# A change to a kernel

A Trainium2 kernel in raw Bass. Each change is traced through the code before it is run; then its result is given, and at the end why.

## The inputs

From the reference program:

~~~python
kernel_name = 'mk_gnn_resnorm_d2_gnn_r8_73b5a0'
~~~

The reference program's inputs, by name, type and shape:

~~~text
x: float32 [12500, 128]
src: int32 [200000]
dst: int32 [200000]
L0_gnn_W_heads: float32 [8, 128, 64]
L0_gnn_a_heads: float32 [8, 128]
L0_gnn_gamma_h: float32 [8, 64]
L0_gnn_beta_h: float32 [8, 64]
L0_gnn_W_out: float32 [512, 128]
L0_gnn_a_out: float32 [256]
L0_gnn_gamma_o: float32 [128]
L0_gnn_beta_o: float32 [128]
L0_gnn_W_res: float32 [128, 128]
L0_gnn_b_res: float32 [128]
L1_gnn_Wl0: float32 [128, 128]
L1_gnn_Wr0: float32 [128, 128]
L1_gnn_b0: float32 [128]
L1_gnn_g0: float32 [128]
L1_gnn_be0: float32 [128]
L1_gnn_rm0: float32 [128]
L1_gnn_rv0: float32 [128]
L1_gnn_Wl1: float32 [128, 128]
L1_gnn_Wr1: float32 [128, 128]
L1_gnn_b1: float32 [128]
L1_gnn_g1: float32 [128]
L1_gnn_be1: float32 [128]
L1_gnn_rm1: float32 [128]
L1_gnn_rv1: float32 [128]
~~~

## The kernel

This version passes the check below. Parts that the changes do not touch are left out, as marked.

~~~python
from contextlib import ExitStack
import numpy as np
import concourse.bass as bass
from concourse import mybir
F32 = mybir.dt.float32
I32 = mybir.dt.int32
I16 = mybir.dt.int16
BF16 = mybir.dt.bfloat16
ALU = mybir.AluOpType
ACT = mybir.ActivationFunctionType
AX = mybir.AxisListType.X
ds = bass.ds
N = 12500
E = 200000
D = 128
H = 8
DH = 64
NP_ = 125
NT = N // NP_
TC = 4
CH = TC * NP_
NC = N // CH
EP = 125
ET = E // EP
TH = 8
# ... lines 26 to 32 stand in the diff
WHOLE = NS
SW = SN + WIN
NW = N + WIN
HP = H // 2
NFC = SN // CH
K0 = 2 * H + 1
K1 = 3
# ... lines 40 to 48 left out
    def __init__(self, eng, sem, base=0):
        self.eng, self.sem, self.base, self.k = eng, sem, base, 0
# ... lines 51 to 61 left out
def gnn_kernel(nc, x, src_t, dst_t, dst, W_heads, a_heads, gamma_h, beta_h, W_out, a_out, gamma_o, beta_o,
               W_res, b_res, Wl0, Wr0, b0, g0, be0, rm0, rv0, Wl1, Wr1, b1, g1, be1, rm1, rv1, out):
    ctx = ExitStack()
    with ctx:
        def sb(name, shape, dt=F32):
            return ctx.enter_context(nc.sbuf_tensor(name, shape, dt))
        def psb(name, shape):
            return ctx.enter_context(nc.psum_tensor(name, shape, F32))
        def part(buf, p, at, *dims):
            n = int(np.prod(dims))
            names = "abc"[:len(dims)]
            v = buf[0:p, at:at + n]
            if len(dims) == 1:
                return v
            return v.rearrange(f"p ({' '.join(names)}) -> p {' '.join(names)}", **dict(zip(names, dims)))
        def sem(name):
            return ctx.enter_context(nc.semaphore(name))
        def dram(name, shape, dt=F32):
            return nc.dram_tensor(name, shape, dt).ap()
        t_gat0 = dram("t_gat0", (N, ROW0))
# ... lines 82 to 89 stand in the diff
        y1_d = dram("y1_d", (HP, D, N))
        base_d = dram("base_d", (NV, NPAIR), I32)
        baser_d = dram("baser_d", (NV, NPAIR), I32)
        acc = sb("acc", [128, H * SW])
        den = sb("den", [H, NW])
        acc8 = acc[:, :].rearrange("p (h n) -> p h n", h=H)
        dstf = sb("dstf", [EP, ET], I16)
        dsti = acc[0:EP, 0:ET].bitcast(I32)
        basef = sb("basef", [EP, NV, NPAIR], I16)
        basei = acc[0:EP, 2048:2048 + NV * NPAIR].bitcast(I32)
        baser = sb("baser", [1, NV * NPAIR], I32)
        lohi = sb("lohi", [1, 2 * NS + NV], I32)
# ... lines 102 to 128 stand in the diff
        a_bc = acc[:, 16384:16384 + 2 * H * DH].rearrange("p (h j) -> p h j", h=H)
# ... lines 130 to 136 stand in the diff
        stats = acc[:, H * SW - HP * NC * 6:].rearrange("p (h c k) -> p h c k", h=HP, c=NC)
        mv = sb("mv", [128, HP, 2])
        scl = sb("scl", [128, HP])
        shf = sb("shf", [128, HP])
# ... lines 141 to 154 left out
        nsc = part(acc, NP_, 0, NT, 2 * H)
        nwin = part(acc, NP_, 2048, NT, K0)
        nlr = part(acc, NP_, 4096, NT, H)
        nres = part(acc, NP_, 5120, NT, K0)
        nw3 = acc[0:NP_, 7168:7168 + NT * 3 * K0 // 2].bitcast(BF16).rearrange("p (t k) -> p t k", t=NT)
        pairs_i = acc[0:SB, 8192:8192 + 2 * TH * EP].bitcast(I32)
# ... lines 161 to 171 stand in the diff
        NCAND = 2 * NS + NV
        cand = sb("cand", [SB, NCAND])
        ccol = sb("ccol", [NCAND, 1])
        lh = sb("lh", [1, NCAND])
        xt = part(acc, NP_, 12544, 2, TC, D)
        ht = part(acc, NP_, 12544 + 2 * TC * D, 2, TC, D)
# ... lines 178 to 182 left out
        d8, q8, e8, r8 = (part(acc, H, 12544 + 2 * CH * i, 2, CH) for i in range(4))
        lnst = sb("lnst", [NP_, 2, TC, 6])
        lnmv = sb("lnmv", [NP_, 2, TC, 2])
        lnr = sb("lnr", [NP_, 2, TC])
        psa = psb("psa", [128, 4, 512])
        psc = psb("psc", [128, 4, 512])
# ... lines 189 to 194 stand in the diff
        phase = sem("phase")
        sp_in = sem("sp_in")
        sp_out = sem("sp_out")
# ... lines 198 to 215 left out
        rows_in = [sem(f"rows_in{i}") for i in range(2)]
        adw_in = [sem(f"adw_in{i}") for i in range(2)]
        ohb_ready = sem("ohb_ready")
        oh_ready = sem("oh_ready")
        oht_ps = sem("oht_ps")
        oht_sb = sem("oht_sb")
# ... lines 222 to 227 stand in the diff
        dve_w = sem("dve_w")
        dve_r = sem("dve_r")
        fl_ps = sem("fl_ps")
# ... lines 231 to 240 left out
        n_bn = phase_sems("n_bn", ("in0", "in1", "add", "bound", "expd", "rec", "bc", "row", "stat", "own", "out0", "out1"))
        n_msg = phase_sems("n_msg", ("in0", "in1", "out0", "out1"), ("mps", "row", "msb", "dsb", "used", "stored"))
        n_gn = phase_sems("n_gn", ("in0", "in1", "add", "bound", "expd", "rec", "bc", "own"), ("row",))
# ... lines 244 to 251 left out
        def node_ranges(eng, spec, run, after=None):
            def rounds(s0, v, lo, hi):
                longest = eng.value_load(lohi[0:1, ds(v + 2 * NS, 1)], min_val=1, max_val=N)
                with eng.Fori(0, longest, WIN) as w0:
                    run(s0, v, lo, hi, w0)
            if spec["parts"]:
                with eng.Fori(0, NS) as s:
                    lo = eng.value_load(lohi[0:1, ds(s + NS, 1)], min_val=0, max_val=SB - 1)
                    hi = eng.value_load(lohi[0:1, ds(s, 1)], min_val=1, max_val=SB)
                    rounds(s * SN, s, lo, hi)
                    if after:
                        after(s)
            else:
                rounds(0, WHOLE, 0, SB)
        def halves(eng, lo, hi, nxt, front, main):
            front(lo, 0, True)
            with eng.Fori(lo, hi) as b:
                main(b, 0, lambda: front(b, 1, False))
                eng.reg_mov(nxt, b + 1)
                eng.reg_alu(nxt, nxt, SB - 1, ALU.min)
                ahead = eng.snap(nxt, min_val=0, max_val=SB - 1)
                main(b, 1, lambda: front(ahead, 0, False))
        MAX_ROUNDS = NS * (SN // WIN + 1) + 3 * (N // WIN + 1)
        MAX_BLOCKS = (SB + 1) * MAX_ROUNDS
        MAX_HALVES = 2 * MAX_BLOCKS
        def count(eng, reg, most):
            eng.reg_add(reg, reg, 1)
            return eng.snap(reg, min_val=1, max_val=most)
        def value(eng, reg, most=MAX_HALVES):
            return eng.snap(reg, min_val=1, max_val=most)
        G0 = dict(table=t_gat0, width=ROW0, heads=H, weighted=True, parts=True, window=win0_d, k=K0, cols=SN, count=True)
        G1 = dict(table=t_gat1, width=ROW1, heads=1, weighted=True, parts=False, window=win1_d, k=K1, cols=N, count=True)
        S0 = dict(table=t_sage0, width=D, heads=1, weighted=False, parts=False, cols=N, count=True)
        S1 = dict(table=t_sage1, width=D, heads=1, weighted=False, parts=False, cols=N, count=False)
        def acc_view(spec):
            return acc8 if spec["heads"] == H else acc[:, 0:NW].rearrange("p (h n) -> p h n", h=1)
        def sums(q, h):
            return psa[:, q, 0:h * WIN]
# ... lines 290 to 309 stand in the diff
                eng.wait_ge(S["row"], e + (u + 1 + primed))
                eng.dma_start(rows_of(table, e + u), src[:, u, :, 0:width]).then_inc(S[f"out{u}"], 16)
            def stored(e, u):
                eng.wait_ge(S[f"out{u}"], e * 8 + 16)
                eng.sem_inc(S["stored"], 1)
# ... lines 315 to 325 stand in the diff
                              pattern=[[-1, 128]], channel_multiplier=1).then_inc(cst, 1)
            for r in range(2):
                v = sel[:, :, r * DH:(r + 1) * DH]
                eng.affine_select(out=v, in_=v, compare_op=ALU.not_equal, fill=1.0, base=-r,
                                  pattern=[[-2, HP], [0, DH]], channel_multiplier=1).then_inc(cst, 1)
            eng.iota(iota_w[:, :], pattern=[[1, WIN]], base=0, channel_multiplier=0,
                     allow_small_or_imprecise_dtypes=True).then_inc(cst, 1)
            eng.iota(pidx[:, 0:1], pattern=[[0, 1]], base=1, channel_multiplier=1,
                     allow_small_or_imprecise_dtypes=True).then_inc(cst, 1)
            eng.iota(pidx[:, 1:2], pattern=[[0, 1]], base=SB, channel_multiplier=-1,
                     allow_small_or_imprecise_dtypes=True).then_inc(cst, 1)
            eng.sem_inc(adx_ready, 2)
# ... lines 338 to 343 stand in the diff
                for s_ in S["primed"]:
                    eng.sem_inc(s_, 2)
# ... lines 346 to 374 stand in the diff
            def run(s0, v, lo, hi, w0):
                def front(blk, half, first):
                    if not spec["weighted"]:
                        return
                    f = count(eng, nf, MAX_HALVES)
                    eng.load(bases, baser[0:1, ds(v * NPAIR + blk * (2 * PAIRS) + half * PAIRS, PAIRS)])
                    eng.wait_ge(adx_ready, f + 1 if first else f)
                    for q in range(PAIRS):
# ... lines 383 to 389 stand in the diff
                        eng.reg_add(ni, ni, 1)
                    next_front()
                    eng.reg_mov(nxt[1], blk + 1)
                    eng.reg_alu(nxt[1], nxt[1], SB - 1, ALU.min)
                    eng.wait_ge(rows_in[half], value(eng, nb) * (16 * TH))
                    load_idx(half, eng.snap(nxt[1], min_val=0, max_val=SB - 1))
                eng.reg_add(ni, ni, 1)
                for half in range(2):
                    load_idx(half, lo)
                halves(eng, lo, hi, nxt[0], front, main)
                for half in range(2):
                    eng.wait_ge(idx_in[half], value(eng, ni) * 16)
                eng.sem_inc(alone, 1)
            def after(s):
                eng.wait_ge(rng_done, s + 1)
                eng.dma_start(den0_d[:, ds(s * SN, SN)], den[:, 0:SN]).then_inc(den_out, 16)
                for i in range(NCHUNK):
                    p, ck, u = i % HP, i // HP, i % 2
                    eng.wait_ge(fl_sb, s * NCHUNK + (i + 1 + 2))
                    eng.dma_start(y1_d[p, :, ds(s * SN + ck * CH, CH)], stg[:, u, :]).then_inc(fl_out[u], 16)
                    for k in ([i - 1] if i else []) + ([i] if i == NCHUNK - 1 else []):
                        eng.wait_ge(fl_out[k % 2], s * (16 * NCHUNK // 2) + 16 * (k // 2 + 1))
                        eng.sem_inc(fl_free, 1)
            node_ranges(eng, spec, run, after)
        def sp_node(eng, S, first, second=None):
# ... lines 415 to 423 left out
        def _(eng):
            regs = [eng.alloc_register(f"{n}_sp") for n in ("nb", "ni", "nf")]
            bases = [eng.alloc_register(f"base_sp{q}") for q in range(PAIRS)]
            for r in regs:
                eng.reg_mov(r, 0)
            regs.append([eng.alloc_register(f"nxt_sp{i}") for i in range(2)])
            n_in, n_out = [0], [0]
            def load(dst_, src_, **kw):
                eng.dma_start(dst_, src_, **kw).then_inc(sp_in, 16)
                n_in[0] += 1
# ... lines 434 to 439 stand in the diff
            load(a_bc[:, :, :], a_heads.rearrange("(o h) j -> o h j", o=1).to_broadcast([128, H, 2 * DH]))
            load(woa[:, :, 0:D], W_out.rearrange("(c p) n -> p c n", p=128))
            load(ao_bc[:, :, :], a_out.rearrange("(o r j) -> o r j", o=1, r=2).to_broadcast([128, 2, D]))
# ... lines 443 to 448 left out
            store(base_d.rearrange("v (p q) -> p v q", p=SB), tb_bi[:, :, :])
            store(baser_d.rearrange("v (p q) -> p v q", p=SB), tb_ri[:, :, :])
            eng.wait_ge(sp_out, 16 * n_out[0])
            load(basei, base_d.rearrange("(o v) q -> o (v q)", o=1).to_broadcast([EP, NV * NPAIR]))
            load(baser[:, :], baser_d.rearrange("(o v) q -> o (v q)", o=1))
            eng.wait_ge(sp_in, 16 * n_in[0])
# ... lines 455 to 462 stand in the diff
            phase_end(eng, 2)
            sp_pass(eng, G0, regs, bases)
            eng.wait_ge(den_out, 16 * NS)
            phase_end(eng, 3)
            S = n_bn
            def load_chunk(e, u):
                eng.dma_start(y1[:, u, :, :], chunk(y1_d, (e + u) * CH)).then_inc(S[f"in{u}"], 16)
                eng.dma_start(d8[:, u, :], den0_d[:, ds((e + u) * CH, CH)]).then_inc(S[f"in{u}"], 16)
                eng.dma_start(q8[:, u, :], dsc0_d[:, ds((e + u) * CH, CH)]).then_inc(S[f"in{u}"], 16)
# ... lines 472 to 474 left out
            def chunk_free(e, u):
                eng.wait_ge(S["stat"], e + (u + 1))
                eng.wait_ge(S[f"out{u}"], e * 8 + 16)
                eng.sem_inc(alone, 1)
            by_chunk(eng, load_chunk, store_chunk, chunk_free)
            phase_end(eng, 4)
            def load_again(e, u):
                eng.wait_ge(n_msg["used"], e + (u + 1))
# ... lines 483 to 490 stand in the diff
            sp_pass(eng, G1, regs, bases)
            phase_end(eng, 6)
            load(w_a[:, :], W_res)
            def load_scores(e, u):
                eng.wait_ge(n_gn["row"], e + (u + 1))
                eng.dma_start(q8[0:1, u, :], dsc1_d[:, ds((e + u) * CH, CH)]).then_inc(n_gn[f"in{u}"], 16)
# ... lines 497 to 522 left out
        LOADS_13 = LOADS_10 + 16 * 7
        def act_pass(eng, spec, nf, nm, nxt):
            h = spec["heads"]
# ... lines 526 to 536 stand in the diff
                    u = i % 2
                    eng.wait_ge(fl_ps, s * NCHUNK + (i + 1))
                    eng.wait_ge(fl_free, s * NCHUNK + (i + 1))
                    eng.activation(stg[:, u, :], psa[:, u, 0:CH], ACT.Copy).then_inc(fl_sb, 1)
            node_ranges(eng, spec, lambda s0, v, lo, hi, w0: halves(eng, lo, hi, nxt, front, main), after)
        def act_bound(eng, S, h, loads):
            eng.wait_ge(m_ready, 1 if h == H else 2)
            def add(e, u):
                eng.wait_ge(S[f"in{u}"], e * (8 * loads) + 16 * loads)
                eng.activation(e8[0:h, u, :], q8[0:h, u, :], ACT.Identity, bias=a8[0:h, 0:1]).then_inc(S["add"], 1)
            def exponential(e, u):
                eng.wait_ge(S["bound"], e + (u + 1))
                eng.activation(e8[0:h, u, :], r8[0:h, u, :], ACT.Exp, bias=m8[0:h, 0:1], scale=-1.0).then_inc(S["expd"], 1)
            by_chunk(eng, add, exponential)
        def act_node(eng, S, affine, norm):
            def copies(e, u):
                eng.wait_ge(S["mps"], e + (u + 1))
                cols = acc[:, ds((e + u) * CH, CH)]
# ... lines 555 to 560 left out
                eng.activation(xT[:, u, :], psc[:, u, 0:CH], ACT.Copy).then_inc(S["xsb"], 1)
# ... lines 562 to 567 left out
            eng.activation(ap, ap, ACT.Sqrt).then_inc(sqrt_done, 1)
        @block.scalar
        def _(eng):
# ... lines 571 to 577 stand in the diff
            def copy_x(e, u):
                eng.wait_ge(S["mps"], e + (u + 1))
                eng.wait_ge(S["xps"], e + (u + 1))
                eng.activation(xT[:, u, :], psc[:, u, 0:CH], ACT.Copy).then_inc(S["xsb"], 1)
            def copy_scores(e, u):
                eng.wait_ge(S["mps"], e + (u + 3))
                eng.activation(den[:, ds((e + u) * CH, CH)], psc[0:H, 2 + u, 0:CH], ACT.Copy).then_inc(S["asb"], 1)
# ... lines 585 to 592 left out
            def copy_rows(e, u):
# ... lines 594 to 596 left out
                eng.activation(rowb[:, u, :, 0:D + 2].rearrange("p (a b) k -> p a b k", a=2),
                               psa[0:NP_, 2 * u:2 * u + 2, 0:2 * (D + 2)].rearrange("p a (b k) -> p a b k", b=2),
                               ACT.Copy).then_inc(S["row"], 1)
# ... lines 600 to 615 left out
            phase_end(eng, 13)
            act_node(eng, n_fin[2], False, True)
# ... lines 618 to 624 stand in the diff
                if not spec["weighted"]:
# ... lines 626 to 632 stand in the diff
            def scores(half):
                f = value(eng, nf)
                eng.wait_ge(oht_sb, f)
# ... lines 636 to 670 stand in the diff
            def after(s):
                eng.wait_ge(rng_done, s + 1)
                for i in range(NCHUNK):
                    p, ck, u = i % HP, i // HP, i % 2
                    eng.wait_ge(fl_sb, s * NCHUNK + (i + 1))
                    for r in range(2):
                        last = eng.matmul(psa[:, u, 0:CH], wz[:, 2 * p + r, :],
# ... lines 678 to 684 stand in the diff
            if spread:
                eng.wait_ge(mx_diag, spread)
                eng.matmul(p_adx[:, 0:h], ones[0:h, 0:128], t8[0:h, 0:h], start=True, stop=True).then_inc(mx_bc, 1)
        def pe_transpose(eng, S, tile, loads):
            def stage(e, u):
                eng.wait_ge(S[f"in{u}"], e * (8 * loads) + 16 * loads)
                eng.wait_ge(S["xsb"], e + (u + 1))
                for t in range(TC):
                    last = eng.transpose(psc[:, u, t * NP_:(t + 1) * NP_], tile[:, u, t, :], ident[0:NP_, 0:NP_])
                last.then_inc(S["xps"], 1)
            return stage
        def pe_node(eng, S, tile, loads, left_w, right_w, bias):
            def products(e, u):
# ... lines 698 to 700 left out
                for t in range(TC):
                    o = psa[0:NP_, u, t * D:(t + 1) * D]
                    cols = slice(t * NP_, (t + 1) * NP_)
                    eng.matmul(o, aT[:, u, cols], left_w, start=True, stop=False)
                    eng.matmul(o, xT[:, u, cols], right_w, start=False, stop=False)
                    last = eng.matmul(o, ones[0:1, 0:NP_], bias, start=False, stop=True)
                last.then_inc(S["mps"], 1)
# ... lines 708 to 718 stand in the diff
            eng.matmul(p_adx[0:1, 0:NCAND], ccol[:, 0:1], ident[0:NCAND, 0:NCAND], start=True, stop=True).then_inc(lh_row, 1)
            phase_end(eng, 1)
            S = n_x
            def node_scores(e, u):
# ... lines 723 to 728 left out
                eng.matmul(psc[0:H, 2 + u, 0:CH], wa[:, H:2 * H], xT[:, u, :], start=True, stop=True).then_inc(S["mps"], 1)
# ... lines 730 to 737 left out
            def spread_heads(e, u):
                eng.wait_ge(S["rec"], e + (u + 1))
                for p in range(HP):
                    last = eng.matmul((psa, psc)[u][:, p, 0:CH], sel[:, p, :], r8[:, u, :], start=True, stop=True)
                last.then_inc(S["bc"], 1)
            by_chunk(eng, spread_heads)
            eng.wait_ge(bn_ready, 1)
            for p in range(HP):
                last = eng.matmul(p_den[0:1, 0:D + 2], shf[:, p:p + 1], woa[:, p, :], start=(p == 0), stop=(p == HP - 1))
            last.then_inc(bias_ps, 1)
            phase_end(eng, 4)
            S = n_msg
            def messages(e, u):
                eng.wait_ge(S[f"in{u}"], e * 8 + 16)
                eng.wait_ge(S["row"], e + (u + 1))
                for t in range(TC):
# ... lines 754 to 756 left out
                    last = eng.matmul(o, ones[0:1, 0:NP_], brow[:, :], start=False, stop=True)
                last.then_inc(S["mps"], 1)
# ... lines 759 to 762 left out
                eng.matmul(o, brow[:, D + 1:D + 2], ones[0:1, 0:CH], start=False, stop=True).then_inc(S["used"], 1)
# ... lines 764 to 770 left out
            def spread_row(S):
                def spread(e, u):
                    eng.wait_ge(S["rec"], e + (u + 1))
                    eng.matmul(psa[:, u, 0:CH], ones[0:1, 0:128], r8[0:1, u, :], start=True, stop=True).then_inc(S["bc"], 1)
# ... lines 775 to 791 left out
        class DynLinks:
            def __init__(self, eng, sem_, reg):
                self.eng, self.sem, self.reg, self.k = eng, sem_, reg, 0
                self.base = eng.snap(reg, min_val=0, max_val=16 * MAX_HALVES)
            def __call__(self, ins):
                self.k += 1
                ins.then_inc(self.sem, 1)
                self.eng.wait_ge(self.sem, self.base + self.k)
# ... lines 800 to 806 stand in the diff
                return ap.rearrange("p (q i) -> p q i", i=2)
            def run(s0, v, lo, hi, w0):
                def base_at(blk, half):
                    return ds(v * NPAIR + blk * (2 * PAIRS) + half * PAIRS, PAIRS)
                def front(blk, half, first):
                    f = count(eng, nf, MAX_HALVES)
                    link = DynLinks(eng, dve_w, nl)
                    if first and weighted:
                        eng.wait_ge(adx_ready, f + 1)
                    link(eng.tensor_scalar(cur[:, :], basef_v[:, base_at(blk, half)], roff[:, 0:1], s1col[:, 0:1],
# ... lines 817 to 826 stand in the diff
                        count(eng, nb, MAX_BLOCKS)
                    m = count(eng, nm, MAX_HALVES)
                    if weighted:
                        link = DynLinks(eng, dve_w, nl)
                        eng.wait_ge(adx_ready, value(eng, nf) + 2)
                        eng.wait_ge(rows_in[half], value(eng, nb) * (16 * TH))
                        adx = p_adx[0:EP, 0:TH * (2 * h + 1)].rearrange("p (t k) -> p t k", t=TH)
                        t_, l_, m_, d_ = (a[:, :, 0:h] for a in (s_t, s_l, s_m, s_d))
                        eng.tensor_scalar(pen[:, :], adx[:, :, 2 * h], -1.0, BIG, ALU.add, ALU.mult)
                        link(eng.tensor_tensor(t_, rows[:, half * TH:half * TH + TH, D:D + h], adx[:, :, 0:h], ALU.add))
                        link(eng.scalar_tensor_tensor(l_, t_, SLOPE, t_, ALU.mult, ALU.max))
                        link(eng.tensor_tensor(m_, l_, pen[:, :].unsqueeze(2).to_broadcast([EP, TH, h]), ALU.add))
# ... lines 839 to 869 stand in the diff
            def after(s):
                link = Links(eng, dve_r, s * (NCHUNK + 3))
                link(eng.tensor_scalar(s1col[:, :], s1col[:, :], float(SN), None, ALU.add))
                link(eng.memset(roff[:, :], 0.0))
                eng.sem_inc(rng_done, 1)
# ... lines 875 to 880 left out
                link(eng.memset(den[:, 0:SW], 0.0))
                eng.sem_inc(alone, 1)
# ... lines 883 to 889 stand in the diff
            link = Links(eng, dve_l)
            ts, tt = eng.tensor_scalar, eng.tensor_tensor
            def dve_max(h, src, k, spread):
# ... lines 893 to 896 left out
                if spread:
                    ts(t8[0:h, 0:h], ident[0:h, 0:h], a8[0:h, 0:1], None, ALU.mult).then_inc(mx_diag, 1)
                    eng.wait_ge(mx_bc, spread)
                    link(eng.tensor_copy(amax[:, 0:h], p_adx[:, 0:h]))
            def window_rows(h):
# ... lines 902 to 907 left out
                for r in range(3):
                    link(eng.tensor_copy(nw3[:, :, r * k:(r + 1) * k], rest))
                    if r < 2:
                        link(tt(nres[:, :, 0:k], rest, nw3[:, :, r * k:(r + 1) * k], ALU.subtract))
                        rest = nres[:, :, 0:k]
                eng.sem_inc(win_ready, 1)
            def clear_sums(cols_den):
# ... lines 915 to 921 stand in the diff
            by_pair = pairs_f.rearrange("p (q n) -> p q n", n=2 * EP)
            link(eng.tensor_reduce(gmin[:, :], by_pair, axis=AX, op=ALU.min))
            link(eng.tensor_reduce(gmax[:, :], by_pair, axis=AX, op=ALU.max))
            for v in range(NV):
                s0, s1 = (0, N) if v == WHOLE else (v * SN, (v + 1) * SN)
# ... lines 927 to 933 left out
            eng.sem_inc(tables, 1)
# ... lines 935 to 942 left out
            eng.sem_inc(cand_ready, 1)
            eng.wait_ge(cand_t, 1)
            eng.tensor_reduce(ccol[:, :], p_den[0:NCAND, 0:SB], axis=AX, op=ALU.max).then_inc(lh_col, 1)
            eng.wait_ge(lh_row, 1)
            link(eng.tensor_copy(lh[:, :], p_adx[0:1, 0:NCAND]))
            lo = lh[:, NS:2 * NS]
# ... lines 949 to 971 left out
            def score_rows(e, u):
# ... lines 973 to 977 left out
                eng.tensor_copy(nsc[:, ds((e + u) * TC, TC), :], sc).then_inc(S["msb"], 1)
# ... lines 979 to 987 left out
            eng.sem_inc(m_ready, 1)
            def reciprocals(S, h, dens):
                def bound(e, u):
                    eng.wait_ge(S["add"], e + (u + 1))
                    a = e8[0:h, u, :]
                    eng.scalar_tensor_tensor(r8[0:h, u, :], a, SLOPE, a, ALU.mult, ALU.max).then_inc(S["bound"], 1)
                def inverse(e, u):
# ... lines 995 to 999 left out
                    eng.sem_inc(S["rec"], 1)
                return bound, inverse
            def normalise_heads(e, u):
# ... lines 1003 to 1005 left out
                tt(yv, yv, (psa, psc)[u][:, :, 0:CH], ALU.mult).then_inc(S["row"], 1)
                eng.wait_ge(S["row"], e + (u + 1))
                for p in range(HP):
                    last = eng.bn_stats(stats[:, p, ds(e + u, 1), :].rearrange("p o k -> p (o k)"), y1[:, u, p, :])
                last.then_inc(S["stat"], 1)
# ... lines 1011 to 1014 left out
            def inverse_sqrt(out_, var, eps, k):
                link(ts(out_, var, eps, None, ALU.add))
                eng.sem_inc(sqrt_arg, 1)
# ... lines 1018 to 1029 left out
            eng.sem_inc(bn_ready, 1)
# ... lines 1031 to 1034 left out
            def keep_scores(e, u):
                eng.wait_ge(S["row"], e + (u + 3))
                ts(nsc[:, ds((e + u) * TC, TC), 0:2], rowb[:, u, :, D:D + 2], 1.0, None, ALU.mult).then_inc(S["msb"], 1)
                eng.wait_ge(S["used"], e + (u + 3))
                ts(den[0:1, ds((e + u) * CH, CH)], psc[0:1, u, 0:CH], 1.0, None, ALU.mult).then_inc(S["dsb"], 1)
# ... lines 1040 to 1052 left out
            eng.sem_inc(m_ready, 1)
            def normalise(e, u):
                S = n_gn
                eng.wait_ge(S["bc"], e + (u + 1))
                cols = acc[:, ds((e + u) * CH, CH)]
                tt(cols, cols, psa[:, u, 0:CH], ALU.mult).then_inc(S["row"], 1)
# ... lines 1059 to 1066 left out
            def layer_norm(S):
                def centre(e, u):
# ... lines 1069 to 1073 left out
                    eng.sem_inc(S["msb"], 1)
                    for t in range(TC):
                        last = eng.bn_stats(lnst[:, u, t, :], zt[:, u, t, :])
                    own(last)
                    eng.sem_inc(alone, 1)
                    for t in range(TC):
                        last = eng.bn_aggr(lnmv[:, u, t, :], lnst[:, u, t, :])
                    own(last)
                    own(ts(lnr[:, u, :], lnmv[:, u, :, 1], LN_EPS, None, ALU.add))
                    eng.sem_inc(S["var"], 1)
                def scale(e, u):
# ... lines 1085 to 1087 left out
                    for t in range(TC):
                        z = zt[:, u, t, :]
                        last = ts(z, z, lnmv[:, u, t, 0:1], lnr[:, u, t:t + 1], ALU.subtract, ALU.mult)
                    own(last)
                    eng.sem_inc(S["row"], 1)
# ... lines 1093 to 1099 left out
            def neighbour_means(S, first):
                def inverse(e, u):
# ... lines 1102 to 1109 left out
                    eng.sem_inc(S["rec"], 1)
                def scale(e, u):
                    eng.wait_ge(S["bc"], e + (u + 1))
                    cols = acc[:, ds((e + u) * CH, CH)]
# ... lines 1114 to 1129 left out
            def relu(e, u):
# ... lines 1131 to 1135 left out
                eng.sem_inc(S["msb"], 1)
# ... lines 1137 to 1173 left out
~~~

## The check

Each version is built for the chip and then run in the instruction-level simulator with its race detector on. The run must end, and the outputs must be finite and agree with the reference within bounds. A version can fail by a data race, a semaphore race, a deadlock, NaN or inf, wrong values, a read of memory that it has not written, or a refusal by the build. The simulator fills memory that was never written with NaN and refuses most reads of bytes that still belong to an earlier tile. The race detector takes semaphore waits and drains, with what follows from them, as order. Queue order serves between TensorE's matmuls and transposes, except in the row-tile case below; on another engine it does not order a compute instruction's write after an earlier compute instruction's read, whatever the distance. It also counts as data races, when nothing orders them, two engines on one PSUM bank and 32-partition quadrant, reads included; two matmuls from different row tiles of one tiling mode into one bank and quadrant; and two Pool instructions in which different Q7 cores both read or both write the same 16 partitions, the cores being counted from each operand's start partition. A wait on an engine's compute instruction covers its earlier compute instructions. Most reads of SBUF or PSUM bytes last written under another tensor's name are refused, padding included.

## Change 1, to the kernel above

~~~diff
--- before.py
+++ after.py
@@ -26,7 +26,7 @@
 PAIRS = TH // 2
 SB = ET // (2 * TH)
 NPAIR = ET // 2
-WIN = 24
+WIN = 22
 NS = 5
 SN = N // NS
 NV = NS + 1
@@ -82,8 +82,8 @@
         t_gat1 = dram("t_gat1", (N, ROW1))
         t_sage0 = dram("t_sage0", (N, D))
         t_sage1 = dram("t_sage1", (N, D))
-        win0_d = dram("win0_d", (NW, 3 * K0), BF16)
-        win1_d = dram("win1_d", (NW, 3 * K1), BF16)
+        win0_d = dram("win0_d", (3, NW, K0), BF16)
+        win1_d = dram("win1_d", (3, NW, K1), BF16)
         dsc0_d = dram("dsc0_d", (H, N))
         dsc1_d = dram("dsc1_d", (1, N))
         den0_d = dram("den0_d", (H, N))
@@ -102,27 +102,27 @@
         rows_all = sb("rows", [EP, 2 * TH * ROW0])
         rows = rows_all[:, :].rearrange("p (t k) -> p t k", t=2 * TH)
         idx = sb("idx", [EP, 2 * TH], I32)
-        adw = sb("adw", [WIN, 2, PAIRS, 3 * K0], BF16)
+        adw = sb("adw", [3 * WIN, 2, PAIRS, K0], BF16)
         cur = sb("cur", [EP, PAIRS])
         rel = sb("rel", [EP, TH])
         oh = sb("oh", [EP, 2, TH, WIN])
-        ohb = sb("ohb", [EP, 2, TH, WIN], BF16)
-        oht = sb("oht", [WIN, TH, EP], BF16)
+        ohb = sb("ohb", [EP, 2, TH, 3 * WIN], BF16)
+        oht = sb("oht", [3 * WIN, TH, EP], BF16)
         s_t = sb("s_t", [EP, TH, H])
         s_l = sb("s_l", [EP, TH, H])
         s_m = sb("s_m", [EP, TH, H])
         s_d = sb("s_d", [EP, TH, H])
         pen = sb("pen", [EP, TH])
         smax = sb("smax", [EP, TH, H])
-        wgt = sb("wgt", [EP, TH, H])
-        rhs_all = sb("rhs", [128, TH * H * WIN])
-        rhs = rhs_all[0:EP, :].rearrange("p (t k) -> p t k", t=TH)
+        wgt = sb("wgt", [EP, 2, TH, H])
+        rhs = sb("rhs", [EP, 2, TH, H * WIN])
         s1col = sb("s1col", [EP, 1])
         roff = sb("roff", [EP, 1])
         ident = sb("ident", [128, 128])
         identb = sb("identb", [128, 128], BF16)
         iota_w = sb("iota_w", [EP, WIN])
         ones = sb("ones", [128, CH])
+        zeros = sb("zeros", [128, 128])
         sel = sb("sel", [H, HP, 128])
         w_sb = acc[:, 14400:14400 + H * DH].rearrange("p (h j) -> p h j", h=H)
         wz = sb("wz", [128, H, 128])
@@ -130,7 +130,7 @@
         wa = sb("wa", [128, 2 * H])
         prod = acc[:, 0:HP * D]
         woa = sb("woa", [128, HP, D + 2])
-        wob = sb("wob", [128, HP, D + 2])
+        wob = part(acc, 128, 16768, HP, D + 2)
         ao_bc = acc[:, 17500:17500 + 2 * D].rearrange("p (r j) -> p r j", r=2)
         gh = sb("gh", [128, HP])
         bh = sb("bh", [128, HP])
@@ -161,11 +161,8 @@
         pairs_f = acc[0:SB, 12288:12288 + 2 * TH * EP]
         gmin = sb("gmin", [SB, 2 * PAIRS])
         gmax = sb("gmax", [SB, 2 * PAIRS])
-        tb_b = sb("tb_b", [SB, NV, 2 * PAIRS])
-        tb_r = sb("tb_r", [SB, NV, 2 * PAIRS])
-        tb_e = sb("tb_e", [SB, NV, 2 * PAIRS])
-        tb_bi = sb("tb_bi", [SB, NV, 2 * PAIRS], I32)
-        tb_ri = sb("tb_ri", [SB, NV, 2 * PAIRS], I32)
+        tb_b, tb_r, tb_e, tb_bi, tb_ri = (part(acc, SB, 7168 + i * NV * 2 * PAIRS, NV, 2 * PAIRS) for i in range(5))
+        tb_bi, tb_ri = (t.bitcast(I32) for t in (tb_bi, tb_ri))
         bmn = sb("bmn", [SB, 2])
         tch = sb("tch", [SB, 3])
         pidx = sb("pidx", [SB, 2])
@@ -189,6 +186,7 @@
         p_oht = psc[:, 0, :].bitcast(BF16).rearrange("p (t n) -> p t n", t=TH)
         p_adx = psc[:, 1, :]
         p_den = psc[:, 2, :]
+        p_dens = (psc[:, 2, :], psc[:, 3, :])
         cst = sem("cst")
         cst_l = sem("cst_l")
         alone = sem("alone")
@@ -222,6 +220,7 @@
         adx_ready = sem("adx_ready")
         exp_arg = sem("exp_arg")
         wgt_ready = sem("wgt_ready")
+        den_ps = sem("den_ps")
         rhs_ready = sem("rhs_ready")
         sums_ps = sem("sums_ps")
         sums_used = sem("sums_used")
@@ -290,20 +289,22 @@
         NCHUNK = HP * NFC
         def rows_of(table, c):
             return table[ds(c * CH, CH), :].rearrange("(t p) w -> p t w", p=NP_)
-        def pool_pass(eng, spec, ni, nm):
+        def pool_pass(eng, spec, ni, nk):
             def run(s0, v, lo, hi, w0):
                 with eng.Fori(lo, hi):
                     i = count(eng, ni, MAX_BLOCKS)
                     for half in range(2):
-                        m = count(eng, nm, MAX_HALVES)
+                        k = count(eng, nk, MAX_HALVES)
                         eng.wait_ge(idx_in[half], i * 16)
-                        eng.wait_ge(sums_ps, m * PAIRS)
-                        eng.sem_inc(alone, 1)
                         for j in range(half * TH, half * TH + TH):
+                            if j % 2 == 0:
+                                eng.wait_ge(sums_ps, k * PAIRS + (j % TH // 2 + 1))
+                                eng.sem_inc(alone, 1)
                             eng.indirect_dma_start(rows[:, j, 0:spec["width"]], None, spec["table"],
                                                    bass.IndirectOffsetOnAxis(ap=idx[:, j:j + 1], axis=0)
                                                    ).then_inc(rows_in[half], 16)
                 eng.reg_add(ni, ni, 1)
+                eng.reg_add(nk, nk, 1)
             node_ranges(eng, spec, run)
         def pool_store(eng, S, primed, src, table, width):
             def store(e, u):
@@ -315,11 +316,12 @@
             by_chunk(eng, store, stored)
         @block.gpsimd
         def _(eng):
-            ni, nm = (eng.alloc_register(f"{n}_pool") for n in ("ni", "nm"))
+            ni, nk = (eng.alloc_register(f"{n}_pool") for n in ("ni", "nk"))
             eng.reg_mov(ni, 0)
-            eng.reg_mov(nm, 0)
+            eng.reg_mov(nk, 0)
             link = Links(eng, cst_l)
             eng.memset(ones[:, :], 1.0).then_inc(cst, 1)
+            eng.memset(zeros[:, :], 0.0).then_inc(cst, 1)
             link(eng.memset(ident[:, :], 0.0))
             link(eng.memset(sel[:, :, :], 0.0))
             eng.affine_select(out=ident[:, :], in_=ident[:, :], compare_op=ALU.not_equal, fill=1.0, base=0,
@@ -338,6 +340,7 @@
             eng.sem_inc(sums_ps, 2 * PAIRS)
             eng.sem_inc(sums_used, 2 * PAIRS)
             eng.sem_inc(rhs_ready, PAIRS)
+            eng.sem_inc(den_ps, 1)
             eng.sem_inc(fl_sb, 2)
             eng.sem_inc(fl_free, 2)
             for S in (n_x, n_bn, n_msg, n_gn, *n_fin):
@@ -346,29 +349,29 @@
             phase_end(eng, 1)
             pool_store(eng, n_x, 0, rowb, t_gat0, ROW0)
             phase_end(eng, 2)
-            pool_pass(eng, G0, ni, nm)
+            pool_pass(eng, G0, ni, nk)
             phase_end(eng, 3)
             phase_end(eng, 4)
             pool_store(eng, n_msg, 2, rowb, t_gat1, ROW1)
             phase_end(eng, 5)
-            pool_pass(eng, G1, ni, nm)
+            pool_pass(eng, G1, ni, nk)
             phase_end(eng, 6)
             phase_end(eng, 7)
             pool_store(eng, n_fin[0], 0, zt, t_sage0, D)
             phase_end(eng, 8)
-            pool_pass(eng, S0, ni, nm)
+            pool_pass(eng, S0, ni, nk)
             phase_end(eng, 9)
             phase_end(eng, 10)
             pool_store(eng, n_fin[1], 0, zt, t_sage1, D)
             phase_end(eng, 11)
-            pool_pass(eng, S1, ni, nm)
+            pool_pass(eng, S1, ni, nk)
             phase_end(eng, 12)
             phase_end(eng, 13)
             pool_store(eng, n_fin[2], 0, zt, out, D)
             phase_end(eng, 14)
         def sp_pass(eng, spec, regs, bases):
             nb, ni, nf, nxt = regs
-            k3 = 3 * spec.get("k", 0)
+            k = spec.get("k")
             def load_idx(half, block_):
                 eng.dma_start(idx[:, half * TH:half * TH + TH],
                               src_t[:, ds(block_ * (2 * TH) + half * TH, TH)]).then_inc(idx_in[half], 16)
@@ -383,7 +386,7 @@
                         eng.reg_add(bases[q], bases[q], w0)
                         eng.reg_alu(bases[q], bases[q], spec["cols"], ALU.min)
                         at = eng.snap(bases[q], min_val=0, max_val=spec["cols"])
-                        eng.dma_start(adw[:, half, q, 0:k3], spec["window"][ds(at + s0, WIN), :]).then_inc(adw_in[half], 16)
+                        eng.dma_start(adw[:, half, q, 0:k], spec["window"][:, ds(at + s0, WIN), :]).then_inc(adw_in[half], 16)
                 def main(blk, half, next_front):
                     if half == 0:
                         count(eng, nb, MAX_BLOCKS)
@@ -434,6 +437,10 @@
             def store(dst_, src_):
                 eng.dma_start(dst_, src_).then_inc(sp_out, 16)
                 n_out[0] += 1
+            def store_windows(table, k):
+                for r in range(3):
+                    store(table[r, 0:N, :].rearrange("(t p) c -> p t c", p=NP_), nw3[:, :, r * k:(r + 1) * k])
+                    store(table[r, N:NW, :], nw3[0:WIN, 0, r * k:(r + 1) * k])
             load(pairs_i, dst.rearrange("(p n) -> p n", p=SB))
             load(dsti, dst_t)
             load(w_sb[:, :, :], W_heads.rearrange("h k j -> k h j"))
@@ -455,8 +462,7 @@
             phase_end(eng, 1)
             sp_node(eng, n_x, x)
             eng.wait_ge(win_ready, 1)
-            store(win0_d[0:N, :].rearrange("(t p) c -> p t c", p=NP_), nw3[:, :, :])
-            store(win0_d[N:NW, :], nw3[0:WIN, 0, :])
+            store_windows(win0_d, K0)
             eng.wait_ge(n_x["asb"], NC + 2)
             store(dsc0_d, den[:, 0:N])
             eng.wait_ge(sp_out, 16 * n_out[0])
@@ -483,8 +489,7 @@
                 eng.dma_start(y1[:, u, :, :], chunk(y1_d, (e + u) * CH)).then_inc(n_msg[f"in{u}"], 16)
             by_chunk(eng, load_again)
             eng.wait_ge(win_ready, 2)
-            store(win1_d[0:N, :].rearrange("(t p) c -> p t c", p=NP_), nw3[:, :, 0:3 * K1])
-            store(win1_d[N:NW, :], nw3[0:WIN, 0, 0:3 * K1])
+            store_windows(win1_d, K1)
             store(dsc1_d, den[0:1, 0:N])
             eng.wait_ge(sp_out, 16 * n_out[0])
             phase_end(eng, 5)
@@ -526,11 +531,11 @@
             def front(blk, half, first):
                 f = count(eng, nf, MAX_HALVES)
                 eng.wait_ge(oht_ps, f)
-                eng.activation(oht[:, :, :], p_oht[0:WIN, :, 0:EP], ACT.Copy).then_inc(oht_sb, 1)
+                eng.activation(oht[:, :, :], p_oht[0:3 * WIN, :, 0:EP], ACT.Copy).then_inc(oht_sb, 1)
             def main(blk, half, next_front):
                 m = count(eng, nm, MAX_HALVES)
                 eng.wait_ge(exp_arg, m)
-                eng.activation(wgt[:, :, 0:h], s_d[:, :, 0:h], ACT.Exp).then_inc(wgt_ready, 1)
+                eng.activation(wgt[:, half, :, 0:h], s_d[:, :, 0:h], ACT.Exp).then_inc(wgt_ready, 1)
                 next_front()
             def after(s):
                 for i in range(NCHUNK):
@@ -571,7 +576,7 @@
             nf, nm, nxt = (eng.alloc_register(f"{n}_act") for n in ("nf", "nm", "nxt"))
             eng.reg_mov(nf, 0)
             eng.reg_mov(nm, 0)
-            eng.wait_ge(cst, 7)
+            eng.wait_ge(cst, 8)
             eng.activation(identb[:, :], ident[:, :], ACT.Copy)
             phase_end(eng, 1)
             S = n_x
@@ -618,7 +623,7 @@
             phase_end(eng, 14)
         nwins = []
         def pe_pass(eng, spec, regs):
-            nb, nf, nm, nxt = regs
+            nb, nf, nm, nk, nxt = regs
             h, k = spec["heads"], spec.get("k")
             def front(blk, half, first):
                 count(eng, nf, MAX_HALVES)
@@ -626,7 +631,7 @@
                     return
                 eng.wait_ge(ohb_ready, value(eng, nf))
                 for j in range(TH):
-                    last = eng.transpose(p_oht[0:WIN, j, 0:EP], ohb[:, half, j, :], identb[0:EP, 0:EP])
+                    last = eng.transpose(p_oht[0:3 * WIN, j, 0:EP], ohb[:, half, j, :], identb[0:EP, 0:EP])
                 last.then_inc(oht_ps, 1)
                 if first:
                     scores(half)
@@ -636,35 +641,35 @@
                 count(eng, nwins[half], MAX_HALVES)
                 eng.wait_ge(adw_in[half], value(eng, nwins[half]) * (16 * PAIRS))
                 for j in range(TH):
-                    for r in range(3):
-                        last = eng.matmul(p_adx[0:EP, j * k:(j + 1) * k], oht[:, j, :],
-                                          adw[:, half, j // 2, r * k:(r + 1) * k], start=(r == 0), stop=(r == 2))
+                    last = eng.matmul(p_adx[0:EP, j * k:(j + 1) * k], oht[:, j, :], adw[:, half, j // 2, 0:k],
+                                      start=True, stop=True)
                 last.then_inc(adx_ready, 1)
             def main(blk, half, next_front):
                 if half == 0:
                     count(eng, nb, MAX_BLOCKS)
                 m = count(eng, nm, MAX_HALVES)
-                if not spec["weighted"]:
-                    eng.wait_ge(oh_ready, value(eng, nf))
-                next_front()
+                kk = count(eng, nk, MAX_HALVES)
                 if spec["weighted"]:
                     eng.wait_ge(wgt_ready, m)
-                elif spec["count"]:
-                    eng.wait_ge(sums_used, m * PAIRS + PAIRS)
-                eng.wait_ge(rows_in[half], value(eng, nb) * (16 * TH))
-                for j in range(TH if spec["count"] else 0):
-                    left = wgt[:, j, 0:h] if spec["weighted"] else ones[0:EP, 0:1]
-                    eng.matmul(p_den[0:h, (j // 2) * WIN:(j // 2 + 1) * WIN], left, oh[:, half, j, :],
-                               start=(j % 2 == 0), stop=(j % 2 == 1))
+                else:
+                    eng.wait_ge(oh_ready, value(eng, nf))
+                    eng.wait_ge(rows_in[half], value(eng, nb) * (16 * TH))
+                if spec["count"]:
+                    for j in range(TH):
+                        left = wgt[:, half, j, 0:h] if spec["weighted"] else ones[0:EP, 0:1]
+                        last = eng.matmul(p_dens[half][0:h, (j // 2) * WIN:(j // 2 + 1) * WIN], left,
+                                          oh[:, half, j, :], start=(j % 2 == 0), stop=(j % 2 == 1))
+                    if spec["weighted"]:
+                        last.then_inc(den_ps, 1)
+                next_front()
                 for q in range(PAIRS):
                     if q == PAIRS // 2 and spec["weighted"]:
                         scores(1 - half)
                     if spec["weighted"]:
                         eng.wait_ge(rhs_ready, m * PAIRS + (q + 1))
-                    else:
-                        eng.wait_ge(sums_used, m * PAIRS + (q + 1))
+                    eng.wait_ge(sums_used, kk * PAIRS + (q + 1))
                     for j in (2 * q, 2 * q + 1):
-                        right = rhs[:, j, 0:h * WIN] if spec["weighted"] else oh[:, half, j, :]
+                        right = rhs[:, half, j, 0:h * WIN] if spec["weighted"] else oh[:, half, j, :]
                         last = eng.matmul(sums(q, h), rows[:, half * TH + j, 0:D], right,
                                           start=(j == 2 * q), stop=(j == 2 * q + 1))
                     last.then_inc(sums_ps, 1)
@@ -678,7 +683,16 @@
                                           acc8[:, 2 * p + r, ck * CH:(ck + 1) * CH], start=(r == 0), stop=(r == 1))
                     last.then_inc(fl_ps, 1)
                 eng.wait_ge(fl_sb, (s + 1) * NCHUNK + 2)
-            node_ranges(eng, spec, lambda s0, v, lo, hi, w0: halves(eng, lo, hi, nxt, front, main), after)
+            def run(s0, v, lo, hi, w0):
+                kk = count(eng, nk, MAX_HALVES)
+                for q in range(PAIRS):
+                    eng.wait_ge(sums_used, kk * PAIRS + (q + 1))
+                    if spec["count"]:
+                        eng.matmul(p_dens[1][0:h, q * WIN:(q + 1) * WIN], zeros[:, 0:h], ident[:, 0:WIN],
+                                   start=True, stop=True)
+                    eng.matmul(sums(q, h), zeros[:, :], ones[:, 0:h * WIN], start=True, stop=True).then_inc(sums_ps, 1)
+                halves(eng, lo, hi, nxt, front, main)
+            node_ranges(eng, spec, run, after)
         def pe_max(eng, h, k, spread):
             eng.wait_ge(mx_part, k)
             eng.transpose(p_den[0:h, 0:EP], col1[0:EP, 0:h], ident[0:EP, 0:EP]).then_inc(mx_t, 1)
@@ -708,11 +722,11 @@
             by_chunk(eng, pe_transpose(eng, S, tile, loads), products)
         @block.tensor
         def _(eng):
-            regs = [eng.alloc_register(f"{n}_pe") for n in ("nb", "nf", "nm", "nxt")]
+            regs = [eng.alloc_register(f"{n}_pe") for n in ("nb", "nf", "nm", "nk", "nxt")]
             nwins.extend(eng.alloc_register(f"nwin{i}_pe") for i in range(2))
             for r in regs + nwins:
                 eng.reg_mov(r, 0)
-            eng.wait_ge(cst, 7)
+            eng.wait_ge(cst, 8)
             eng.wait_ge(cand_ready, 1)
             eng.transpose(p_den[0:NCAND, 0:SB], cand[:, :], ident[0:SB, 0:SB]).then_inc(cand_t, 1)
             eng.wait_ge(lh_col, 1)
@@ -800,7 +814,7 @@
             def end(self):
                 self.eng.reg_add(self.reg, self.reg, self.k)
         def dve_pass(eng, spec, regs, bases):
-            nb, nf, nm, nxt, nl = regs
+            nb, nf, nm, nk, nxt, nl = regs
             h, acc_v, weighted = spec["heads"], acc_view(spec), spec["weighted"]
             basef_v = basef[:, :, :].rearrange("p v q -> p (v q)")
             def pairs(ap):
@@ -817,10 +831,14 @@
                                            ALU.add, ALU.min))
                     link(eng.tensor_tensor(pairs(rel[:, :]), pairs(dstf[:, ds(blk * (2 * TH) + half * TH, TH)]),
                                            cur[:, :].unsqueeze(2).to_broadcast([EP, PAIRS, 2]), ALU.subtract))
-                    for buf, ready in ([(ohb, ohb_ready)] if weighted else []) + [(oh, oh_ready)]:
-                        eng.tensor_tensor(buf[:, half, :, :], iota_w[:, :].unsqueeze(1).to_broadcast([EP, TH, WIN]),
-                                          rel[:, :].unsqueeze(2).to_broadcast([EP, TH, WIN]),
-                                          ALU.is_equal).then_inc(ready, 1)
+                    if weighted:
+                        eng.tensor_tensor(ohb[:, half, :, :].rearrange("p t (r n) -> p t r n", r=3),
+                                          iota_w[:, :].unsqueeze(1).unsqueeze(1).to_broadcast([EP, TH, 3, WIN]),
+                                          rel[:, :].unsqueeze(2).unsqueeze(2).to_broadcast([EP, TH, 3, WIN]),
+                                          ALU.is_equal).then_inc(ohb_ready, 1)
+                    eng.tensor_tensor(oh[:, half, :, :], iota_w[:, :].unsqueeze(1).to_broadcast([EP, TH, WIN]),
+                                      rel[:, :].unsqueeze(2).to_broadcast([EP, TH, WIN]),
+                                      ALU.is_equal).then_inc(oh_ready, 1)
                     link.end()
                 def main(blk, half, next_front):
                     if half == 0:
@@ -839,31 +857,51 @@
                         eng.tensor_tensor(d_, m_, adx[:, :, h:2 * h], ALU.subtract).then_inc(exp_arg, 1)
                         link(eng.tensor_tensor(smax[:, :, 0:h], smax[:, :, 0:h], m_, ALU.max))
                         link.end()
+                    if not weighted:
+                        add_sums(1 - half)
+                        next_front()
+                        set_bases(blk, half)
+                        return
+                    if spec["count"]:
+                        eng.wait_ge(den_ps, m)
+                        eng.sem_inc(alone, 1)
                     next_front()
-                    if weighted:
-                        eng.wait_ge(wgt_ready, m)
-                        for q in range(PAIRS):
-                            two = slice(2 * q, 2 * q + 2)
-                            eng.tensor_tensor(rhs[:, two, 0:h * WIN].rearrange("p t (h j) -> p t h j", h=h),
-                                              oh[:, half, two, :].unsqueeze(2).to_broadcast([EP, 2, h, WIN]),
-                                              wgt[:, two, 0:h].unsqueeze(3).to_broadcast([EP, 2, h, WIN]),
-                                              ALU.mult).then_inc(rhs_ready, 1)
+                    def weighted_onehots(q):
+                        if q == 0:
+                            eng.wait_ge(wgt_ready, m)
+                        two = slice(2 * q, 2 * q + 2)
+                        eng.tensor_tensor(rhs[:, half, two, 0:h * WIN].rearrange("p t (h j) -> p t h j", h=h),
+                                          oh[:, half, two, :].unsqueeze(2).to_broadcast([EP, 2, h, WIN]),
+                                          wgt[:, half, two, 0:h].unsqueeze(3).to_broadcast([EP, 2, h, WIN]),
+                                          ALU.mult).then_inc(rhs_ready, 1)
+                    add_sums(1 - half, weighted_onehots)
+                    set_bases(blk, half)
+                def set_bases(blk, half):
                     eng.load(bases, baser[0:1, base_at(blk, half)])
-                    link = DynLinks(eng, dve_w, nl)
                     for q in range(PAIRS):
                         eng.reg_add(bases[q], bases[q], w0)
                         eng.reg_alu(bases[q], bases[q], spec["cols"], ALU.min)
+                def add_sums(half, before=None):
+                    kk = count(eng, nk, MAX_HALVES)
+                    link = DynLinks(eng, dve_w, nl)
+                    for q in range(PAIRS):
+                        if before:
+                            before(q)
                         at = eng.snap(bases[q], min_val=0, max_val=spec["cols"])
                         a = acc_v[:, :, ds(at, WIN)]
-                        eng.wait_ge(sums_ps, m * PAIRS + (q + 1 + PAIRS))
+                        eng.wait_ge(sums_ps, kk * PAIRS + (q + 1 + PAIRS))
                         if spec["count"]:
                             dn = den[0:h, ds(at, WIN)]
-                            eng.tensor_tensor(dn, dn, p_den[0:h, q * WIN:(q + 1) * WIN], ALU.add).then_inc(dve_w, 1)
+                            eng.tensor_tensor(dn, dn, p_dens[half][0:h, q * WIN:(q + 1) * WIN],
+                                              ALU.add).then_inc(dve_w, 1)
                             link.k += 1
                         link(eng.tensor_tensor(a, a, sums(q, h).rearrange("p (h j) -> p h j", h=h), ALU.add))
                         eng.sem_inc(sums_used, 1)
                     link.end()
+                for q in range(PAIRS):
+                    eng.reg_mov(bases[q], spec["cols"])
                 halves(eng, lo, hi, nxt, front, main)
+                add_sums(1)
                 link = DynLinks(eng, dve_w, nl)
                 link(eng.tensor_scalar(roff[:, :], roff[:, :], float(WIN), None, ALU.add))
                 link.end()
@@ -883,7 +921,7 @@
             node_ranges(eng, spec, run, after)
         @block.vector
         def _(eng):
-            regs = [eng.alloc_register(f"{n}_dve") for n in ("nb", "nf", "nm", "nxt", "nl")]
+            regs = [eng.alloc_register(f"{n}_dve") for n in ("nb", "nf", "nm", "nk", "nxt", "nl")]
             bases = [eng.alloc_register(f"base_dve{q}") for q in range(PAIRS)]
             for r in regs:
                 eng.reg_mov(r, 0)
@@ -915,7 +953,7 @@
                 link(eng.memset(acc[:, :], 0.0))
                 if cols_den:
                     link(eng.memset(den[:, :], 0.0))
-            eng.wait_ge(cst, 7)
+            eng.wait_ge(cst, 8)
             eng.wait_ge(sp_in, LOADS_1)
             link(eng.tensor_copy(dstf[:, :], dsti))
             link(eng.tensor_copy(pairs_f, pairs_i))
~~~

### Trace

1. The diff, hunk by hunk.
- `WIN` 24 to 22; `SW` 2522, `NW` 12522.
- `win0_d`/`win1_d` become (3, NW, K); `adw`, `oht` get 66 partitions, `ohb` 66 columns.
- `wgt`, `rhs` gain a half index; new `zeros`; `wob` and `tb_*` move into `acc`.
- `p_dens` = `psc` banks 2 and 3; new semaphore `den_ps`, primed 1; `cst` 7 to 8.
- Pool waits on `sums_ps` per pair with counter `nk`.
- SP: 3-D window load, `store_windows`.
- ACT: 66-partition copy, `wgt[:, half]`.
- PE: one score matmul per j; den matmuls moved ahead of `next_front()`; a zero group starts each `run`.
- DVE: `add_sums` lags one half; `set_bases`; trailing `add_sums(1)`.

2. Shapes. `p_oht` has 1024 bf16 per bank, 128 per j, 66 partitions, starts at multiples of 256 bytes. The run of 125 is odd; the Trainium skill, PSUM page, says the half-word after the last element is zeroed, here column 125 of each slot, which `0:EP` never reads. The score matmul contracts 66 partitions: partition r·22+n of `oht` equals onehot(n), and of `adw` holds plane r, row n. The sum over r equals the old three-matmul group. The DMA moves 3·22·17 elements on both sides, partition from dim 0. The zero matmul is `zeros[128,128]` by `ones[:, 0:176]`, 176 ≤ 500. `cst` increments: ones, zeros, ident, two sel, three iota = 8.

3. SBUF growth per partition, in bytes. `acc` shrinks 8·2·4 = 64, `den` 8. `rhs` 6144 to 2·8·176·4 = 11264, +5120. `ohb` 768 to 2112, +1344. `adw` 816 to 272, −544. `oh` −128, `iota_w` −8, `wgt` +256, `zeros` +512, `wob` −2080, `tb_*` −960. Net about +3440. `ROW0` and other tiles are left out, so the total cannot be formed.

4. Aliases in `acc` (20176 columns). `wob` covers 16768..17288. `a_bc` is 16384 + 2·8·64 = 16384..17408. These overlap by 520 columns. `ao_bc` starts at 17500, `stats` at 20176 − 600 = 19576; both clear. The lines that write and read `wob` are left out. `woa` is used with `shf` after `bn_ready` in phase 4, long after `a_bc` is loaded in phase 1; the printed lines show no simultaneous use. `tb_*` cover 7168..7408, below `pairs_i` at 8192, inside `nw3`, which is written in phase 2 after the stores are awaited by `wait_ge(sp_out, ...)` and `phase_end(eng, 1)`.

5. `sums_ps` and `sums_used`, both primed 8. PE group kk (kk = 1 is the zero group), pair q, raises `sums_ps` to 8 + 4(kk−1) + q + 1 = 4kk + 5 + q. DVE `add_sums` number kk waits `kk*PAIRS + (q + 1 + PAIRS)` = 4kk + q + 5: an exact match. DVE raises `sums_used` to 4kk + 5 + q. PE waits 4kk + q + 1, which is DVE's add kk−1, pair q: bank q of `psa` is free. For kk = 1 the values 5..8 are primed. Per run of M halves, PE counts M+1, DVE M plus the trailing add, Pool M plus `reg_add(nk, nk, 1)`; aligned.

6. Pool. Half m of the first run has k = m and waits 4m + p + 1 = group m−1, pair p. Group m−1 is main m−2, the last reader of `rows` of the same half, pair p. DVE's read of `rows[..., D:D+h]` in main m−2 precedes its `rhs_ready`, which PE awaits before that group. In a second run the first half has k = M+2 and waits group M+1, main M: stricter than needed, and PE reaches it without Pool.

7. `rhs`, `wgt`, `oh`. DVE main m writes `rhs[:, half]` pair q, last read by PE group m−1; DVE awaited that group in main m−1 (`add_sums` number m−1... the count in main m is kk = m, so main m−1 waited for group m−1). Closed. `rhs_ready` primed 4: write q of main m gives 4m + q + 1, PE's value. ACT writes `wgt[:, half]` after `exp_arg` m; PE's den read of main m−2 is covered by DVE's `wait_ge(den_ps, m-1)`. `den_ps` equals 1 + mains finished, so `wait_ge(den_ps, m)` means den of main m−1, the last reader of the `oh` half that `next_front()` rewrites. DVE's own reads of that half precede linked adds.

8. Banks 2 and 3, weighted pass G0, first run. DVE main 1 (half 0) calls `add_sums(1)` with kk = 1 and reads `p_dens[1]`, bank 3, partitions 0..7, four times; each read is followed by a linked add and `sem_inc(sums_used, 1)` (9..12). The next writer of bank 3 is PE main 2 (half 1), den matmuls, which wait only `wgt_ready` ≥ 2. Is the read ordered before? `wgt_ready` 2 follows `exp_arg` 2, raised in DVE main 2, after main 1's linked adds were awaited. Ordered. In general PE den m writes the bank read by `add_sums` in DVE main m−1; the same chain holds. The trailing `add_sums(1)` reads bank 3 and the next zero group waits `sums_used` for pair q only.

9. That last point needs numbers. Zero group kk, q = 0 waits 4kk + 1: DVE's trailing add, pair 0 only. It then writes `p_dens[1][0:h, 0:22]`, bank 3, quadrant 0. DVE's reads of pairs 1..3, `p_dens[1][0:h, 22:88]`, sit in the same bank and quadrant and are not yet covered. The Trainium skill, PSUM page, states that disjoint columns of one bank and quadrant still collide. This arises only when one `run` follows another without a barrier, that is a second round `w0 = 22`; `after` and `phase_end` order the other cases. Even the first run has the mirror case: DVE's read for q = 0 waits `sums_ps` ≥ 9, covering zero matmuls of q = 0 only, while PE writes q = 1..3 into bank 3. In G0 DVE main 1 first waits `adx_ready` ≥ nf + 2 = 3, raised by `scores(0)`, a later PE instruction than the whole zero group; that closes it for weighted passes.

10. The same place in S0 (unweighted, `count=True`). DVE: `front(lo, 0, True)` waits only its own links, then main 1 goes directly to `add_sums(1)`. It waits `sums_ps` for zero pair 0 and reads `p_dens[1][0:1, 0:22]`. PE's zero den matmul for q = 1 writes `p_dens[1][0:1, 22:44]` after `sums_used` ≥ 4kk + 2, which is the previous run's add and is already met. No wait places it before or after DVE's q = 0 read: the read covers PE only up to the q = 0 sums matmul, and PE does not await DVE's `sums_used` for this group until group kk+1. Two engines on bank 2+1 = 3, quadrant 0, unordered, on every schedule.

11. Further in S0: PE main 2 writes bank 3 after `oh_ready` ≥ nf. `nf` is 2 there; DVE raises it in `next_front()` after `add_sums(1)` of main 1, so that is ordered. DVE's front in main m rewrites `oh[:, 1-half]` after awaiting group m, its reader; closed. No wait cycle appeared in steps 5 to 8.

12. Forecast. Counters, shapes and values hold. Space (step 3) and `wob` (step 4) rest on unseen lines. The printed lines give a bank conflict on `psc` bank 3 between the per-pair zero matmuls and DVE's reads of `p_dens[1]`: possible already in G0 or G1 if a range needs a second round, certain at the first `add_sums` of S0. The run is expected to stop on a data race.

Verdict before the run: it fails with a data race (chance of passing: 10 in 100).

### Result

The version failed with a data race.

~~~text
PsumBankConflict: PSUM bank conflict (core 0): DVE READ(psc) and the earlier PE WRITE(psc) both use PSUM bank 7, partitions 0-31, and nothing orders them: the earlier instruction is PE instruction #14794 and engine DVE is only synchronized with PE instructions through #14789.
Prior Instruction I-3688 :  PE Matmult wait:S[sums_used]>=R[PE_tmp_3685] out=[dt.float32@psc_set+1602:[[2048, 1], [1, 22]]] in=[dt.float32@ident_set:[[128, 128], [1, 22]], dt.float32@zeros_set:[[128, 128], [1, 1]]] start_tensor_calc=True stop_tensor_calc=True tile_size=(128, 32) tile_position=(0, 0) 
Current Instruction I-6171 : DVE TensorTensor out=[dt.float32@den_set:R[DVE_tmp_6174][[12522, 1], [1, 22]]] in=[dt.float32@den_set:R[DVE_tmp_6174][[12522, 1], [1, 22]], dt.float32@psc_set+1536:[[2048, 1], [1, 22]]] op=AluOpType.add  update:S[dve_w]++1
~~~

## Trying a fix

Step 10 found this fault. PE #14794 writes `psc` at 1602 = 1536 + 3·22, zero pair 3; DVE, covered through #14789, reads pair 0 at 1536. All dens must precede the first `sums_ps` increment; step 9's mirror case needs every earlier add awaited too.

~~~diff
--- before.py
+++ after.py
@@ -686,9 +686,10 @@
             def run(s0, v, lo, hi, w0):
                 kk = count(eng, nk, MAX_HALVES)
-                for q in range(PAIRS):
-                    eng.wait_ge(sums_used, kk * PAIRS + (q + 1))
-                    if spec["count"]:
+                eng.wait_ge(sums_used, kk * PAIRS + PAIRS)
+                if spec["count"]:
+                    for q in range(PAIRS):
                         eng.matmul(p_dens[1][0:h, q * WIN:(q + 1) * WIN], zeros[:, 0:h], ident[:, 0:WIN],
                                    start=True, stop=True)
+                for q in range(PAIRS):
                     eng.matmul(sums(q, h), zeros[:, :], ones[:, 0:h * WIN], start=True, stop=True).then_inc(sums_ps, 1)
                 halves(eng, lo, hi, nxt, front, main)
~~~

The first `sums_ps` increment of a zero group now follows all four writes to bank 3 of `psc`, so DVE's pair 0 read is ordered after them. The wait for 4kk + 4 equals the count after the previous `add_sums`, primed for kk = 1, and covers all its reads. That add needs only earlier PE groups, so no cycle arises. No count or space changes. The rest of S0 and all of S1 have yet to run and could hide another fault. Chance of passing: 82 in 100.

The patched version passed the check.

The run confirms that no race or deadlock is left that the check finds (the patched version was not run on a chip). The patch cures the fault. It makes the zero matmuls of pairs 0 to 2 wait for pair 3 of the previous add, in S1 too, where no den matmul needs that wait. "All dens must precede" is too strong: DVE could also wait for pair 3. "step 9's mirror case" is step 10's; the wait serves step 9's first case, which no run tested alone.

## Why change 1 failed

The rule comes from the check's text and the Trainium skill, PSUM page: two engines on one bank and quadrant need ordering, disjoint columns included. In the original kernel all den matmuls preceded pair 0's `sums` matmul, so DVE's wait covered them, and S0, the unweighted pass with `count=True`, first waited on `sums_used` for `m * PAIRS + PAIRS`.

By that page an overlap on a chip raises `PSUM_COLLISION` and can give the reader wrong data (not run).

The trace in hindsight. Step 10 decided it, and holds. It took pair 1's write as the example; the message names pair 3's, with the same cause. Its bank 3 of `psc` is the message's bank 7. Step 11's "`nf` is 2 there" holds only when counted from the start of S0, since the register runs on from G0 and G1; the order that it argues is not affected.

The second fault, step 9's next-round zero write against the trailing `add_sums(1)`, was not reported. The patched version removes it with the wait for 4kk + 4.

Steps 3 and 4 rested on left-out lines. The patched version keeps those allocations and aliases, so the space doubt is settled by the build and the `wob` overlap for the simulator.

To carry over. When matmuls write slices of one PSUM bank between per-slice semaphore increments, check that each read by another engine is ordered, before or after, with every write to that bank and quadrant, not just with the write of its own columns. Check this in each variant of the pass, since one variant may lack an earlier wait that covers the others.
